# Filler matmuls to keep the tensor engine busy at three waits: before the row spectrum, before the first mode mixing, and before the first expert layer

A Trainium2 kernel in raw Bass, reviewed for correctness before it was run.

## The reference

~~~python
import numpy as np
import jax
import jax.numpy as jnp
def _softmax(x, axis=-1):
    return jax.nn.softmax(x, axis=axis)
def _gelu(x):
    return jax.nn.gelu(x, approximate=True)
def _silu(x):
    return jax.nn.silu(x)
def _sigmoid(x):
    return jax.nn.sigmoid(x)
def _layernorm(x, axis=-1, eps=1e-05):
    m = jnp.mean(x, axis=axis, keepdims=True)
    v = jnp.var(x, axis=axis, keepdims=True)
    return (x - m) / jnp.sqrt(v + eps)
def _scatter_add(tgt, idx, src, axis=0):
    return tgt.at[idx].add(src)
def _segment_sum(src, seg, n):
    return jax.ops.segment_sum(src, seg, n)
kernel_name = 'mk_metaformer_d2_conv_nchw128_r4_e8d652'
def setup_inputs(seed: int=0):
    np.random.seed(seed)
    _w = jnp.asarray
    def _rec_inputs():
        import jax
        import jax.numpy as jnp
        _gk = jax.random.key(seed)
        x = -7.109e-05 + 0.9999 * jax.random.normal(jax.random.fold_in(_gk, 1), (8, 32, 64, 64), jnp.float32)
        return x
    x = _rec_inputs()
    def _L0_conv_setup():
        import jax, jax.numpy as jnp
        import numpy as np
        B, CIN, COUT, H, W = (8, 32, 32, 64, 64)
        HM0, HM1 = (32, 32)
        W_SCALE = 1.0 / (CIN * COUT)
        key = jax.random.key(seed)
        kx, k1r, k1i, k2r, k2i = jax.random.split(key, 5)
        x = jax.random.normal(kx, (B, CIN, H, W), dtype=jnp.float32)
        w1_real = jax.random.normal(k1r, (CIN, COUT, HM0, HM1), dtype=jnp.float32) * W_SCALE
        w1_imag = jax.random.normal(k1i, (CIN, COUT, HM0, HM1), dtype=jnp.float32) * W_SCALE
        w2_real = jax.random.normal(k2r, (CIN, COUT, HM0, HM1), dtype=jnp.float32) * W_SCALE
        w2_imag = jax.random.normal(k2i, (CIN, COUT, HM0, HM1), dtype=jnp.float32) * W_SCALE
        return {'x': x, 'w1_real': w1_real, 'w1_imag': w1_imag, 'w2_real': w2_real, 'w2_imag': w2_imag}
    _L0_conv_all = _L0_conv_setup()
    _L0_conv_in = {k: v for k, v in _L0_conv_all.items() if k in ('w1_real', 'w1_imag', 'w2_real', 'w2_imag')}
    del _L0_conv_all
    def _L0_ffn_setup():
        import jax, jax.numpy as jnp
        import numpy as np
        B, S, D, E, H, O, K = (128, 512, 32, 16, 128, 32, 8)
        key = jax.random.key(seed)
        k0, k1, k2, k3 = jax.random.split(key, 4)
        x = jax.random.normal(k0, (B, S, D), dtype=jnp.float32)
        gate_w = jax.random.normal(k1, (E, D), dtype=jnp.float32) * (1.0 / np.sqrt(D))
        gate_b = jnp.zeros((E,), dtype=jnp.float32)
        weight1 = jax.random.uniform(k2, (E, D + 1, H), dtype=jnp.float32, minval=-1.0, maxval=1.0) * (1.0 / np.sqrt(D + 1))
        weight2 = jax.random.uniform(k3, (E, H + 1, O), dtype=jnp.float32, minval=-1.0, maxval=1.0) * (1.0 / np.sqrt(H + 1))
        return {'x': x, 'gate_w': gate_w, 'gate_b': gate_b, 'weight1': weight1, 'weight2': weight2}
    _L0_ffn_all = _L0_ffn_setup()
    _L0_ffn_in = {k: v for k, v in _L0_ffn_all.items() if k in ('gate_w', 'gate_b', 'weight1', 'weight2')}
    del _L0_ffn_all
    def _L1_conv_setup():
        import jax, jax.numpy as jnp
        import numpy as np
        import math
        C = 32
        KSIZE = 9
        PAD = KSIZE // 2
        def _conv1d(v, w, b):
            y = jax.lax.conv_general_dilated(v, w, window_strides=(1,), padding=[(PAD, PAD)], dimension_numbers=('NCH', 'OIH', 'NCH'))
            return y + b[None, :, None]
        def _sweep(x, w, b, axis, reverse):
            rows = jnp.moveaxis(x, axis, 0)
            if reverse:
                rows = rows[::-1]
            def step(prev, row):
                new = row + jax.nn.relu(_conv1d(prev, w, b))
                return (new, new)
            _, rest = jax.lax.scan(step, rows[0], rows[1:])
            out = jnp.concatenate([rows[:1], rest], axis=0)
            if reverse:
                out = out[::-1]
            return jnp.moveaxis(out, 0, axis)
        key = jax.random.key(seed)
        ks = jax.random.split(key, 9)
        B, H, W = (32, 18, 50)
        bound = math.sqrt(2.0 / (C * 9 * 5))
        x = jax.random.normal(ks[0], (B, C, H, W), dtype=jnp.float32)
        def wgt(k):
            return jax.random.uniform(k, (C, C, KSIZE), dtype=jnp.float32, minval=-bound, maxval=bound)
        def bia(k):
            return 0.01 * jax.random.normal(k, (C,), dtype=jnp.float32)
        return {'x': x, 'w_d': wgt(ks[1]), 'b_d': bia(ks[2]), 'w_u': wgt(ks[3]), 'b_u': bia(ks[4]), 'w_r': wgt(ks[5]), 'b_r': bia(ks[6]), 'w_l': wgt(ks[7]), 'b_l': bia(ks[8])}
    _L1_conv_all = _L1_conv_setup()
    _L1_conv_in = {k: v for k, v in _L1_conv_all.items() if k in ('w_d', 'b_d', 'w_u', 'b_u', 'w_r', 'b_r', 'w_l', 'b_l')}
    del _L1_conv_all
    def _L1_ffn_setup():
        import jax, jax.numpy as jnp
        import numpy as np
        B, S, D, E, H, O, K = (128, 512, 32, 16, 128, 32, 8)
        key = jax.random.key(seed)
        k0, k1, k2, k3 = jax.random.split(key, 4)
        x = jax.random.normal(k0, (B, S, D), dtype=jnp.float32)
        gate_w = jax.random.normal(k1, (E, D), dtype=jnp.float32) * (1.0 / np.sqrt(D))
        gate_b = jnp.zeros((E,), dtype=jnp.float32)
        weight1 = jax.random.uniform(k2, (E, D + 1, H), dtype=jnp.float32, minval=-1.0, maxval=1.0) * (1.0 / np.sqrt(D + 1))
        weight2 = jax.random.uniform(k3, (E, H + 1, O), dtype=jnp.float32, minval=-1.0, maxval=1.0) * (1.0 / np.sqrt(H + 1))
        return {'x': x, 'gate_w': gate_w, 'gate_b': gate_b, 'weight1': weight1, 'weight2': weight2}
    _L1_ffn_all = _L1_ffn_setup()
    _L1_ffn_in = {k: v for k, v in _L1_ffn_all.items() if k in ('gate_w', 'gate_b', 'weight1', 'weight2')}
    del _L1_ffn_all
    return {'x': x, 'L0_conv_w1_real': _L0_conv_in['w1_real'], 'L0_conv_w1_imag': _L0_conv_in['w1_imag'], 'L0_conv_w2_real': _L0_conv_in['w2_real'], 'L0_conv_w2_imag': _L0_conv_in['w2_imag'], 'L0_ffn_gate_w': _L0_ffn_in['gate_w'], 'L0_ffn_gate_b': _L0_ffn_in['gate_b'], 'L0_ffn_weight1': _L0_ffn_in['weight1'], 'L0_ffn_weight2': _L0_ffn_in['weight2'], 'L1_conv_w_d': _L1_conv_in['w_d'], 'L1_conv_b_d': _L1_conv_in['b_d'], 'L1_conv_w_u': _L1_conv_in['w_u'], 'L1_conv_b_u': _L1_conv_in['b_u'], 'L1_conv_w_r': _L1_conv_in['w_r'], 'L1_conv_b_r': _L1_conv_in['b_r'], 'L1_conv_w_l': _L1_conv_in['w_l'], 'L1_conv_b_l': _L1_conv_in['b_l'], 'L1_ffn_gate_w': _L1_ffn_in['gate_w'], 'L1_ffn_gate_b': _L1_ffn_in['gate_b'], 'L1_ffn_weight1': _L1_ffn_in['weight1'], 'L1_ffn_weight2': _L1_ffn_in['weight2']}
def reference(x, L0_conv_w1_real, L0_conv_w1_imag, L0_conv_w2_real, L0_conv_w2_imag, L0_ffn_gate_w, L0_ffn_gate_b, L0_ffn_weight1, L0_ffn_weight2, L1_conv_w_d, L1_conv_b_d, L1_conv_w_u, L1_conv_b_u, L1_conv_w_r, L1_conv_b_r, L1_conv_w_l, L1_conv_b_l, L1_ffn_gate_w, L1_ffn_gate_b, L1_ffn_weight1, L1_ffn_weight2):
    import jax
    import jax.numpy as jnp
    def _L0_conv_ref(x, w1_real, w1_imag, w2_real, w2_imag):
        import jax, jax.numpy as jnp
        import numpy as np
        B, CIN, COUT, H, W = (8, 32, 32, 64, 64)
        HM0, HM1 = (32, 32)
        W_SCALE = 1.0 / (CIN * COUT)
        b, cin, h, w = x.shape
        cout = w1_real.shape[1]
        hm0, hm1 = (w1_real.shape[2], w1_real.shape[3])
        xf = jnp.fft.rfft2(x, norm='forward')
        w1 = jax.lax.complex(w1_real, w1_imag)
        w2 = jax.lax.complex(w2_real, w2_imag)
        top = jnp.einsum('bixy,ioxy->boxy', xf[:, :, :hm0, :hm1], w1)
        bot = jnp.einsum('bixy,ioxy->boxy', xf[:, :, -hm0:, :hm1], w2)
        out_fft = jnp.zeros((b, cout, h, w // 2 + 1), dtype=xf.dtype)
        out_fft = out_fft.at[:, :, :hm0, :hm1].set(top)
        out_fft = out_fft.at[:, :, -hm0:, :hm1].set(bot)
        return jnp.fft.irfft2(out_fft, s=(h, w), norm='forward')
    def _L0_ffn_ref(x, gate_w, gate_b, weight1, weight2):
        import jax, jax.numpy as jnp
        import numpy as np
        B, S, D, E, H, O, K = (128, 512, 32, 16, 128, 32, 8)
        Bn, Sn, Dn = x.shape
        logits = jnp.einsum('bsd,ed->bse', x, gate_w) + gate_b
        probs = jax.nn.softmax(logits, axis=1)
        vals, idx = jax.lax.top_k(probs.transpose(0, 2, 1), K)
        topv = vals.transpose(0, 2, 1)
        topi = idx.transpose(0, 2, 1)
        flat_idx = topi.reshape(Bn, K * E)
        gathered = jnp.take_along_axis(x, flat_idx[:, :, None], axis=1)
        gathered = gathered.reshape(Bn, K, E, Dn)
        pooled = jnp.einsum('bked,bke->bed', gathered, topv)
        ones = jnp.ones((E, Bn, 1), dtype=x.dtype)
        h = jnp.concatenate([pooled.transpose(1, 0, 2), ones], axis=-1)
        h = jax.nn.gelu(jnp.einsum('ebd,edh->ebh', h, weight1), approximate=False)
        h = jnp.concatenate([h, ones], axis=-1)
        out = jnp.einsum('ebh,eho->ebo', h, weight2)
        out = out.transpose(1, 0, 2)
        weighted = jnp.einsum('beo,bke->bkeo', out, topv).reshape(Bn, K * E, O)
        outputs = jnp.zeros((Bn, Sn, O), dtype=x.dtype)
        outputs = outputs.at[jnp.arange(Bn)[:, None], flat_idx].add(weighted)
        return outputs
    def _L1_conv_ref(x, w_d, b_d, w_u, b_u, w_r, b_r, w_l, b_l):
        import jax, jax.numpy as jnp
        import numpy as np
        import math
        C = 32
        KSIZE = 9
        PAD = KSIZE // 2
        def _conv1d(v, w, b):
            y = jax.lax.conv_general_dilated(v, w, window_strides=(1,), padding=[(PAD, PAD)], dimension_numbers=('NCH', 'OIH', 'NCH'))
            return y + b[None, :, None]
        def _sweep(x, w, b, axis, reverse):
            rows = jnp.moveaxis(x, axis, 0)
            if reverse:
                rows = rows[::-1]
            def step(prev, row):
                new = row + jax.nn.relu(_conv1d(prev, w, b))
                return (new, new)
            _, rest = jax.lax.scan(step, rows[0], rows[1:])
            out = jnp.concatenate([rows[:1], rest], axis=0)
            if reverse:
                out = out[::-1]
            return jnp.moveaxis(out, 0, axis)
        out = _sweep(x, w_d, b_d, axis=2, reverse=False)
        out = _sweep(out, w_u, b_u, axis=2, reverse=True)
        out = _sweep(out, w_r, b_r, axis=3, reverse=False)
        out = _sweep(out, w_l, b_l, axis=3, reverse=True)
        return out
    def _L1_ffn_ref(x, gate_w, gate_b, weight1, weight2):
        import jax, jax.numpy as jnp
        import numpy as np
        B, S, D, E, H, O, K = (128, 512, 32, 16, 128, 32, 8)
        Bn, Sn, Dn = x.shape
        logits = jnp.einsum('bsd,ed->bse', x, gate_w) + gate_b
        probs = jax.nn.softmax(logits, axis=1)
        vals, idx = jax.lax.top_k(probs.transpose(0, 2, 1), K)
        topv = vals.transpose(0, 2, 1)
        topi = idx.transpose(0, 2, 1)
        flat_idx = topi.reshape(Bn, K * E)
        gathered = jnp.take_along_axis(x, flat_idx[:, :, None], axis=1)
        gathered = gathered.reshape(Bn, K, E, Dn)
        pooled = jnp.einsum('bked,bke->bed', gathered, topv)
        ones = jnp.ones((E, Bn, 1), dtype=x.dtype)
        h = jnp.concatenate([pooled.transpose(1, 0, 2), ones], axis=-1)
        h = jax.nn.gelu(jnp.einsum('ebd,edh->ebh', h, weight1), approximate=False)
        h = jnp.concatenate([h, ones], axis=-1)
        out = jnp.einsum('ebh,eho->ebo', h, weight2)
        out = out.transpose(1, 0, 2)
        weighted = jnp.einsum('beo,bke->bkeo', out, topv).reshape(Bn, K * E, O)
        outputs = jnp.zeros((Bn, Sn, O), dtype=x.dtype)
        outputs = outputs.at[jnp.arange(Bn)[:, None], flat_idx].add(weighted)
        return outputs
    def _gn(v, G=32, eps=1e-05):
        B_, C_, H_, W_ = v.shape
        g = v.reshape(B_, G, C_ // G, H_, W_)
        m = jnp.mean(g, axis=(2, 3, 4), keepdims=True)
        s = jnp.var(g, axis=(2, 3, 4), keepdims=True)
        return ((g - m) / jnp.sqrt(s + eps)).reshape(v.shape)
    def _ln_c(v, eps=1e-06):
        m = jnp.mean(v, axis=1, keepdims=True)
        s = jnp.var(v, axis=1, keepdims=True)
        return (v - m) / jnp.sqrt(s + eps)
    def _ln_t(v, eps=1e-05):
        m = jnp.mean(v, axis=-1, keepdims=True)
        s = jnp.var(v, axis=-1, keepdims=True)
        return (v - m) / jnp.sqrt(s + eps)
    def _to_tokens(v):
        B_, C_, H_, W_ = v.shape
        return v.reshape(B_, C_, H_ * W_).transpose(0, 2, 1)
    def _from_tokens(t, like):
        B_, C_, H_, W_ = like.shape
        return t.transpose(0, 2, 1).reshape(B_, C_, H_, W_)
    x = x + _L0_conv_ref(_ln_c(x), L0_conv_w1_real, L0_conv_w1_imag, L0_conv_w2_real, L0_conv_w2_imag)
    t = _to_tokens(x)
    t = t + _L0_ffn_ref(_ln_t(t), L0_ffn_gate_w, L0_ffn_gate_b, L0_ffn_weight1, L0_ffn_weight2)
    x = _from_tokens(t, x)
    x = x + _L1_conv_ref(_ln_c(x), L1_conv_w_d, L1_conv_b_d, L1_conv_w_u, L1_conv_b_u, L1_conv_w_r, L1_conv_b_r, L1_conv_w_l, L1_conv_b_l)
    t = _to_tokens(x)
    t = t + _L1_ffn_ref(_ln_t(t), L1_ffn_gate_w, L1_ffn_gate_b, L1_ffn_weight1, L1_ffn_weight2)
    x = _from_tokens(t, x)
    return x
_drawn_inputs = setup_inputs
def setup_inputs(seed=0):
    import zlib
    import numpy as np
    out = dict(_drawn_inputs(seed))
    spreads = {'L0_ffn_gate_b': (0.0, 0.8), 'L1_ffn_gate_b': (0.0, 0.1)}
    factors = {'L0_conv_w1_real': 8.0,
     'L0_conv_w1_imag': 8.0,
     'L0_conv_w2_real': 8.0,
     'L0_conv_w2_imag': 8.0,
     'L0_ffn_gate_w': 8.0,
     'L0_ffn_weight1': 8.0,
     'L0_ffn_weight2': 8.0,
     'L1_conv_b_d': 8.0,
     'L1_conv_b_u': 8.0,
     'L1_conv_b_r': 8.0,
     'L1_conv_b_l': 8.0,
     'L1_ffn_gate_w': 8.0,
     'L1_ffn_weight1': 8.0,
     'L1_ffn_weight2': 8.0}
    for name, (base, spread) in spreads.items():
        noise = np.random.default_rng([zlib.crc32(name.encode()), seed]).standard_normal(out[name].shape)
        drawn = base * np.exp(spread * noise) if base else spread * noise
        out[name] = jnp.asarray(drawn.astype(out[name].dtype))
    for name, factor in factors.items():
        out[name] = (out[name] * factor).astype(out[name].dtype)
    return out
~~~

## The kernel before

This version passed the check below.

Parts that the change does not touch are left out, as marked.

~~~python
from contextlib import ExitStack
import numpy as np
import concourse.bass as bass
from concourse import mybir
B, C, H, W = 8, 32, 64, 64
P = 128
BL, BH = P // C, B * C // P
TOK = H * W
KY = W // 2
NE, NHID = 16, 128
Q = 4
HO = H // Q
TAPS = 9
NT = TOK // P
BANK = 512
NW = 4
WRUN = W // NW
KYC = 4
NCH = KY // KYC
X8 = H // 2 // Q
WCOLS = 2 * X8 * KYC * 2 * C
NF = BH * TOK
LN_C_EPS, LN_T_EPS = (1e-6, 1e-6), 1e-5
MASKED = -3.0e38
F32 = mybir.dt.float32
BF16 = mybir.dt.bfloat16
ALU = mybir.AluOpType
ACT = mybir.ActivationFunctionType
AX_X = mybir.AxisListType.X
def build_kernel(nc, x_in, dft, wspec, conv_w, conv_b, gate_w, gate_b, w1, w2, b2, own, out):
    with ExitStack() as ctx:
        def sb(name, shape, dt=F32):
            return ctx.enter_context(nc.sbuf_tensor(name, shape, dt))
        def sem(name):
            return ctx.enter_context(nc.semaphore(name))
        RA, RB, RCD = sb("RA", [P, NF]), sb("RB", [P, NF]), sb("RCD", [P, 2 * NF])
        RC, RD = RCD[:, 0:NF], RCD[:, NF:2 * NF]
        RE = sb("RE", [P, 3 * WCOLS])
        PS = ctx.enter_context(nc.psum_tensor("PS", [P, 8, BANK], F32))
# ... lines 40 to 77 left out
        s_df, s_dr = sem("dft_h_full"), sem("dft_h_drained")
        s_if1, s_res = sem("image_full"), sem("residual_added")
        s_pr, s_lg = sem("projected"), sem("logits_scaled")
        s_ld, s_pm = sem("logits_drained"), sem("top8_of_quarter")
# ... lines 82 to 100 left out
        N_SET, N_PAR = 6, 7
# ... lines 102 to 105 left out
        XB = RB[:, :].rearrange("p (s x z r q b) -> p s x z r q b", s=2, x=X8, z=2 * KYC, r=2, q=Q)
        Z = RCD[:, :].rearrange("p (c x w n) -> p c x w n", c=NCH, x=X8, w=2)
        V = RA[:, :].rearrange("p (c x a r n) -> p c x a r n", c=NCH, x=X8, a=2, r=2)
        V_of_b = RA[:, :].rearrange("p (c m b) -> p c m b", c=NCH, b=B)
        WR = RE[:, :].rearrange("p (s a x y n) -> p s a x y n", s=3, a=2, x=X8, y=KYC)
        imtmp = RE[:, 0:2 * 1024].rearrange("p (s n) -> p s n", s=2)
        square = RE[:, 2 * WCOLS:3 * WCOLS].rearrange("p (s n) -> p s n", s=2)
        LT = RD[:, 0:TOK].rearrange("p (t h n) -> p t h n", h=BH, t=NT)
        L = (RB[:, 0:TOK], RC[:, 0:TOK])
        L2, E = RD[:, 0:TOK], RD[:, TOK:2 * TOK]
        WTOK = RE[:, 0:WCOLS].rearrange("p (t n) -> p t n", t=NT)
        XW = RD.rearrange("p (i b o v) -> p i b o v", i=Q, b=B, o=HO)
        XV = RE[:, 0:NF].rearrange("p (j b o v) -> p j b o v", j=Q, b=B, o=HO)
        XF = RB[:, :].rearrange("p (v j b o) -> p (v j) b o", v=HO, j=Q, b=B)
        CO = RD.rearrange("p (k i w t o) -> p k i w t o", k=NW, i=Q, w=WRUN, t=BH)
        X3 = RA[:, :].rearrange("p (k t i w o) -> p k t i w o", k=NW, t=BH, i=Q, w=WRUN)
        rowb = RE[:, NF:NF + 4 * P].rearrange("p (s b v) -> p s b v", s=4, b=B)
        def by_run(ap, k):
            return ap.rearrange("p (o i w) -> p i w o", o=HO, i=Q)[:, :, W - WRUN * (k + 1):W - WRUN * k, :]
        G_T1 = 0
        G_LT = (8, 12)
        LN0, EX0 = (0, 16), (8, 24)
        POOL_GROUPS = (1, 3, 5)
        LNS, EXS = (0, 13), (8, 21)
        def slot(j):
            return banks(2 * (j % 4), 2)
        def wait_drained(eng, j):
            eng.wait_ge(s_da, j // 2 + 1)
            if j >= 1:
                eng.wait_ge(s_dd, (j + 1) // 2)
        def wait_one_drained(eng, j):
            eng.wait_ge(s_dd if j % 2 else s_da, j // 2 + 1)
        def turn_slot(g):
            return banks(2 * (g % 2), 2)
        def dft_slot(g):
            return banks(4 + 2 * (g % 2), 2)
        def f1_pairs(g, i):
            o = RC.rearrange("p (t k r h) -> p t h r k", t=BH, k=KY, r=2)[:, g // 4, 16 * (g % 4):16 * (g % 4) + 16]
            return [(o, i.rearrange("p (h r k) -> p h r k", r=2, k=KY))]
        def t1_pairs(j):
            g = j - G_T1
            return [(RA[:, 1024 * g:1024 * g + 1024], slot(j))]
        def xb_pairs(c, bh):
            pairs = []
            for bl in range(BL):
                for q in range(Q):
                    i = PS[C * bl:C * bl + C, 2 * (c % 2) + bh, :].rearrange("p (z q r x) -> p q z r x", q=Q, r=2, x=X8)
                    o = XB[C * q:C * q + C, c % 2, :, :, :, q, bh * BL + bl].rearrange("p x z r -> p z r x")
                    pairs.append((o, i[:, q]))
            return pairs
        def z_bank(c, k):
            return RCD[:, 2048 * c + BANK * k:2048 * c + BANK * (k + 1)]
        def t2_pairs(c):
            pairs = []
            for bh in range(BH):
                o = RB[:, :].rearrange("p (t k b o) -> p t b k o", t=BH, k=KY, b=BL)[:, bh, :, KYC * c:KYC * c + KYC]
                i = turn_slot(c)[:, BANK * bh:BANK * (bh + 1)].rearrange("p (b y o) -> p b y o", b=BL, y=KYC)
                pairs.append((o, i))
            return pairs
        def if2_pairs(g):
            o = RD.rearrange("p (t h r k) -> p t k r h", t=BH, h=H, r=2)[:, g % 2, 8 * (g // 2):8 * (g // 2) + 8]
            return [(o, dft_slot(g).rearrange("p (k r h) -> p k r h", k=8, r=2))]
        def t3_pairs(g):
            return [(RB[:, 1024 * g:1024 * g + 1024], turn_slot(g))]
        def xw_pairs(g, i):
            i = i.rearrange("p (b o i v) -> p i b o v", b=BL, o=4, i=Q)
            return [(XW[:, k, :, 4 * (g % 4):4 * (g % 4) + 4, :].rearrange("p (b t) o v -> p t b o v", t=BH)[:, g // 4],
                     i[:, k]) for k in range(Q)]
        def ln_slot(g):
            return banks(2 * (g % 4), 2)
        def lt_pair(l, j):
            g = j - G_LT[l]
            if l == 0:
                return L[0][:, 1024 * g:1024 * g + 1024], slot(j)
            return by_run(L[1], g), slot(j).rearrange("p (i w o) -> p i w o", i=Q, w=WRUN)
        def part(x, l, g):
            if l == 0:
                return x[:, 1024 * g:1024 * g + 1024]
            return x.rearrange("p (h w) -> p h w", w=W)[:, :, W - WRUN * (g + 1):W - WRUN * g]
        CW = (E, RC[:, TOK:2 * TOK])
        def centred(l, g):
            return RB[:, 1024 * (7 - g):1024 * (8 - g)] if l else RA[:, 1024 * g:1024 * g + 1024]
        def row_count(s, t):
            return 127 * (s // 2) + 63 * (s % 2) + t + 1
        def row_at(image, s, q, u):
            if s % 2:
                q, u = HO - 1 - q, Q - 1 - u
            if image is XF:
                return XF[:, bass.ds(Q * q + u, 1)].rearrange("p a b o -> p (a b) o")
            qs = bass.ds(q, 1)
            if image is XW:
                return XW[:, u, :, qs, :].rearrange("p b o v -> p b (o v)")
            return XV[:, u, :, :, qs].rearrange("p b o v -> p b (o v)")
        SRC, DST = (XW, XW, XV, XF), (XW, XW, XF, XF)
        MOVED = (5, 5, 4, 2)
        def on_pool(n, m):
            return m == 3 or (m == 2 and n % 2 == 0)
        def wait_columns(eng, j):
            share = sum(on_pool(j, i) for i in range(Q))
            eng.wait_ge(s_ph[j], 16 * (Q * len(MOVED) - share))
            eng.wait_ge(s_php[j], 16 * share)
        def move_rows(eng, n, mine, sems):
            o1 = HO - sum(MOVED[:n])
            o0 = o1 - MOVED[n]
            eng.wait_ge(s_arc, 63 + 63 - Q * o0)
            for j in range(Q):
                for i in range(Q):
                    if mine(j, i):
                        eng.dma_start(XV[C * i:C * i + C, j, :, o0:o1, :],
                                      XW[C * j:C * j + C, i, :, o0:o1, :]).then_inc(sems[j], 16)
        def move_columns(eng, v0, v1, mine, done):
            k = NW - 1 - v0 // (HO // NW)
            w0 = Q * v0 % WRUN
            eng.wait_ge(s_arc, 3 * 63 + 63 - Q * v0)
            for i in range(Q):
                for bl in range(BL):
                    if mine(i, bl):
                        eng.dma_start(CO[C * bl:C * bl + C, k, i, w0:w0 + Q * (v1 - v0)],
                                      XF[C * i:C * i + C, Q * v0:Q * v1, BH * bl:BH * bl + BH, :]
                                      ).then_inc(done, 16)
        def add_conv(eng, k, bh, done):
            eng.tensor_tensor(X3[:, k, bh], CO[:, k, :, :, bh], by_run(RC[:, TOK * bh:TOK * (bh + 1)], k),
                              ALU.add).then_inc(done, 1)
        block = ctx.enter_context(nc.Block())
        @block.sync
        def _(sp):
            for g in range(8):
                sp.dma_start(RA[:, 1024 * g:1024 * g + 1024], x_in[:, 1024 * g:1024 * g + 1024]).then_inc(s_x[g], 16)
            for c in range(2):
                sp.dma_start(RE[:, WCOLS * c:WCOLS * (c + 1)], wspec[c]).then_inc(s_wc[c], 16)
            for o, i in ((conv_sb, conv_w), (convb_sb, conv_b), (gate_sb, gate_w), (gateb_sb, gate_b),
                         (w2_sb, w2), (b2_sb, b2), (own_sb, own)):
                sp.dma_start(o[:], i).then_inc(s_par, 16)
            sp.dma_start(w1_sb[:], w1[0]).then_inc(s_w1[0], 16)
            for c in range(2, NCH):
                if c == 2:
                    sp.wait_ge(s_sum, 8)
                else:
                    sp.wait_ge(s_mix, 4 * (c - 2))
                sp.dma_start(RE[:, WCOLS * (c % 3):WCOLS * (c % 3 + 1)], wspec[c]).then_inc(s_wc[c % 3], 16)
            sp.wait_ge(s_t0, NCH)
            sp.wait_ge(s_t1, NCH)
            sp.dma_start(RC, x_in).then_inc(s_xr, 16)
            sp.wait_ge(s_h, 1)
            sp.dma_start(w1_sb[:], w1[1]).then_inc(s_w1[1], 16)
            for n in range(len(MOVED)):
                move_rows(sp, n, lambda j, i: n < len(MOVED) - 1 or not on_pool(j, i), s_ph)
            for k in range(3):
                move_columns(sp, 12 - 4 * k, 16 - 4 * k, lambda i, bl: True, s_co[k])
            move_columns(sp, 2, 4, lambda i, bl: True, s_co[3])
            move_columns(sp, 0, 2, lambda i, bl: not on_pool(i, bl), s_co[3])
            for i in range(NW):
                sp.wait_ge(s_ad, 16 + 4 * (i + 1))
                sp.dma_start(out[:, 2048 * i:2048 * i + 2048], RA[:, 2048 * i:2048 * i + 2048]).then_inc(s_out, 16)
            sp.wait_ge(s_out, 16 * NW)
        @block.gpsimd
        def _(pool):
            pool.memset(RB[:, :], 0.0).then_inc(s_zero, 1)
            def squares(l):
                for g in POOL_GROUPS:
                    pool.wait_ge(s_xc, 8 * l + g + 1)
                    pool.wait_ge(s_sum, EX0[l] + g - 1)
                    xc = centred(l, g)
                    pool.tensor_tensor(square[:, 1, 0:1024], xc, xc, ALU.mult).then_inc(s_sqp, 1)
            squares(0)
            move_rows(pool, len(MOVED) - 1, on_pool, s_php)
            for k in range(NW - 1):
                pool.wait_ge(s_co[k], 16 * Q * BL)
                for bh in range(BH):
                    add_conv(pool, k, bh, s_x3)
            move_columns(pool, 0, 2, on_pool, s_cop)
            squares(1)
        @block.tensor
        def _(pe):
            def group(j, ins, rhs):
                for n, lhs in enumerate(ins):
                    if rhs is None:
                        m = pe.transpose(blk(slot(j), n), lhs, ident)
                    else:
                        m = pe.matmul(blk(slot(j), n), lhs, rhs, start=True, stop=True)
                m.then_inc(s_full, 1)
            def norm_tokens(ln, src, follow):
                def centre_group(g):
                    if ln == 0:
                        pe.wait_ge(s_x[g], 16)
                    else:
                        pe.wait_ge(s_ad, min(14 + g, 16))
                    if g >= 4:
                        pe.wait_ge(s_fd, 8 * ln + g - 3)
                    for n in range(8):
                        m = pe.matmul(blk(ln_slot(g), n), src(g, n), centre, start=True, stop=True)
                    m.then_inc(s_cen, 1)
                for g in range(4):
                    centre_group(g)
                for g in range(8):
                    pe.wait_ge(s_nrm, 8 * ln + g + 1)
                    follow(g).then_inc(s_ff, 1)
                    if 1 <= g < 5:
                        centre_group(g + 3)
            def keep_warm(bank, n):
                for _ in range(n):
                    pe.matmul(PS[:, bank, 0:P], warm[:, :], warm[:, :], start=True, stop=True)
            pe.wait_ge(s_set, N_SET)
            keep_warm(7, 24)
            pe.wait_ge(s_dft, 16)
            def dft_w(g):
                for n in range(8):
                    m = pe.matmul(blk(ln_slot(g), n), blk(RD, 8 * g + n), fwd_w, start=True, stop=True)
                return m
            norm_tokens(0, lambda g, n: blk(RA, 8 * g + n), dft_w)
            pe.wait_ge(s_fd, 8)
            pe.wait_ge(s_par, 16 * N_PAR)
            for l in range(2):
                m = pe.matmul(PS[:, 6 + l, 0:BL * NE], centre, gate_sb[:, l, :], start=True, stop=True)
            m.then_inc(s_gp, 1)
            for g in range(8):
                if g == 3:
                    pe.wait_ge(s_gpc, 1)
                if g >= 4:
                    wait_one_drained(pe, G_T1 + g - 4)
                group(G_T1 + g, [blk(RC, 8 * g + n) for n in range(8)], None)
            def spectrum(c):
                if c == 0:
                    wait_drained(pe, G_T1 + 7)
                if c >= 2:
                    pe.wait_ge(s_xbd, c - 1)
                    pe.wait_ge(s_xba, c - 1)
                for bh in range(BH):
                    for y in range(KYC):
                        m = pe.matmul(blk(PS[:, 2 * (c % 2) + bh, :], y), blk(RA, bh * KY + c * KYC + y), fwd_h,
                                      start=True, stop=True)
                m.then_inc(s_f2, 1)
            def mix(c):
                pe.wait_ge(s_xbd, c + 1)
                pe.wait_ge(s_xba, c + 1)
                pe.wait_ge(s_wc[c % 3], 16 * (c // 3 + 1))
                for k in range(4):
                    if c >= 1:
                        pe.wait_ge(s_md if k < 2 else s_ma, 2 * (c - 1) + k % 2 + 1)
                    for n in range(8):
                        x, y = divmod(8 * k + n, KYC)
                        for a in range(2):
                            o = PS[64 * a:64 * a + 64, 4 + k, :].rearrange("p (x w y o) -> p x y w o", x=2, w=2, y=KYC)
                            m = pe.matmul(o[:, x % 2, y],
                                          XB[:, c % 2, x, 2 * y + a].rearrange("p r q b -> p (r q b)"),
                                          WR[:, c % 3, a, x, y, :], start=True, stop=True)
                    m.then_inc(s_mix, 1)
            spectrum(0)
            for c in range(NCH):
                if c + 1 < NCH:
                    spectrum(c + 1)
                mix(c)
            for c in range(NCH):
                if c == 0:
                    pe.wait_ge(s_xbd, NCH)
                    pe.wait_ge(s_xba, NCH)
                pe.wait_ge(s_md, 2 * NCH if c else 2)
                pe.wait_ge(s_ma, 2 * NCH if c else 2)
                if c >= 2:
                    pe.wait_ge(s_comb, c - 1)
                    pe.wait_ge(s_tmp, c - 1)
                for w, s in ((0, s_t0), (1, s_t1)):
                    for x in range(X8):
                        m = pe.transpose(blk(banks(4 * (c % 2) + 2 * w, 2), x), Z[:, c, x, w], ident)
                    m.then_inc(s, 1)
            pe.wait_ge(s_comb, NCH)
            pe.wait_ge(s_tmp, NCH)
            def turn(g, ins):
                for n, lhs in enumerate(ins):
                    m = pe.transpose(blk(turn_slot(g), n), lhs, ident)
                m.then_inc(s_tf, 1)
            def turn_spectrum(c):
                if c >= 2:
                    pe.wait_ge(s_td, c - 1)
                turn(c, [V_of_b[:, c, :, b] for b in range(B)])
            def dft_h(g):
                pe.wait_ge(s_td, 2 * (g // 2) + 2)
                if g >= 2:
                    pe.wait_ge(s_dr, g - 1)
                for n in range(8):
                    m = pe.matmul(blk(dft_slot(g), n), blk(RB, KY * (g % 2) + 8 * (g // 2) + n), inv_h,
                                  start=True, stop=True)
                m.then_inc(s_df, 1)
            for c in range(4):
                turn_spectrum(c)
            for g in range(8):
                dft_h(g)
                if g % 2 and g < 5:
                    turn_spectrum(g + 3)
                    turn_spectrum(g + 4)
            def turn_image(g):
                if g == 0:
                    pe.wait_ge(s_dr, 7)
                if g == 4:
                    pe.wait_ge(s_dr, 8)
                pe.wait_ge(s_td, 8 + max(g - 1, 0))
                turn(g, [blk(RD, 8 * g + n) for n in range(8)])
            def dft_w_back(g):
                pe.wait_ge(s_td, 8 + g + 1)
                if g < 2:
                    pe.wait_ge(s_dr, 7 + g)
                else:
                    pe.wait_ge(s_res, g - 1)
                for n in range(8):
                    m = pe.matmul(blk(dft_slot(g), n), blk(RB, 8 * g + n), inv_w, start=True, stop=True)
                m.then_inc(s_if1, 1)
            turn_image(0)
            turn_image(1)
            for g in range(8):
                dft_w_back(g)
                if g + 2 < 8:
                    turn_image(g + 2)
            def experts(l):
                if l == 0:
                    pe.wait_ge(s_gpc, 3)
                    pe.wait_ge(s_res, 8)
                if l == 1:
                    pe.wait_ge(s_st, row_count(3, H - 1))
                for g in range(8):
                    if l == 1:
                        if g < 6:
                            pe.wait_ge(s_x3, 2 * (g // 2) + 2)
                        else:
                            pe.wait_ge(s_x3d, 2)
                    if g >= 2:
                        pe.wait_ge(s_xc, 8 * l + g - 1)
                    for n in range(8):
                        t, bh = 8 * (g // 2) + n, g % 2
                        src = blk(RC, bh * NT + t) if l == 0 else blk(RA, 8 * g + n)
                        m = pe.matmul(PS[:, 4 * (g % 2) + n // 2, 192 * (n % 2):192 * (n % 2) + 192], src,
                                      proj[:, l, :], start=True, stop=True)
                    m.then_inc(s_pr, 1)
                for g in range(4):
                    pe.wait_ge(s_lg, 8 * l + 2 * g + 2)
                    if g % 2 == 0:
                        pe.wait_ge(s_xc, 8 * l + 7 + g // 2)
                    group(G_LT[l] + g, [LT[:, 8 * g + n].rearrange("p h n -> p (h n)") for n in range(8)], None)
                pe.wait_ge(s_ld, 4 * l + 4)
                keep_warm(0, 110)
                pe.wait_ge(s_rs, l + 1)
                pe.transpose(PS[0:1, 6, 0:P], rsum[:, :], ident).then_inc(s_rt, 1)
                def pool_tokens(g):
                    pe.wait_ge(s_wtd, 4 * l + g + 1)
                    for t in range(8 * g, 8 * g + 8):
                        for bh in range(BH):
                            m = pe.matmul(PS[:, 4 + bh, 0:P], blk(centred(l, 2 * (t // 8) + bh), t % 8), WTOK[:, t, :],
                                          start=(t == 0), stop=(t == NT - 1))
                    return m
                for g in range(4):
                    pe.wait_ge(s_ord if l else s_msk, g + 1)
                    if g >= 2:
                        pe.wait_ge(s_wtd, 4 * l + g - 1)
                    for n in range(8):
                        m = pe.transpose(blk(banks(2 * (g % 2), 2), n), blk(CW[l], 8 * g + n), ident)
                    m.then_inc(s_wt, 1)
                    if g == 1:
                        pe.wait_ge(s_rr, l + 1)
                        pe.matmul(PS[0:C, 7, 0:P], ones[:, :], rs_row[:, :], start=True, stop=True).then_inc(s_rb, 1)
                    if g >= 1:
                        pool_tokens(g - 1)
                pool_tokens(3).then_inc(s_pl, 1)
                keep_warm(3, 16)
                pe.wait_ge(s_pc, l + 1)
                pe.wait_ge(s_w1[l], 16)
                for e in range(NE):
                    m = pe.matmul(PS[:, 6, B * e:B * e + B], w1_sb[:, e, :], pooled[:, :, e], start=True, stop=True)
                m.then_inc(s_h, 1)
                keep_warm(3, 8)
                pe.wait_ge(s_g, l + 1)
                for e in range(NE):
                    m = pe.matmul(PS[0:C, 7, B * e:B * e + B], w2_sb[:, l, e, :], hid[:, e, :], start=True, stop=True)
                m.then_inc(s_o, 1)
                keep_warm(3, 8)
                pe.wait_ge(s_ob, l + 1)
                pe.transpose(PS[:, 4, 0:C], eout[:, :, :].rearrange("p b e -> p (b e)"),
                             ident[0:C, 0:C]).then_inc(s_ot, 1)
                keep_warm(3, 10)
                pe.wait_ge(s_os, l + 1)
                for k in range(16):
                    if k >= 4:
                        pe.wait_ge(s_ad, 16 * l + k - 3)
                    if l == 0:
                        bh, ch = divmod(k, 8)
                    else:
                        ch, bh = divmod(k, 2)
                    rhs = CW[l][:, ch * BANK:(ch + 1) * BANK]
                    pe.matmul(PS[:, 4 + k % 4, :], espread[:, BL * bh:BL * bh + BL, :].rearrange("p b o -> p (b o)"), rhs,
                              start=True, stop=True).then_inc(s_sc, 1)
            experts(0)
            def turn_rows(g):
                for n in range(8):
                    bl, hb = divmod(n, 2)
                    m = pe.transpose(blk(ln_slot(g), n), blk(RA, 8 * g + BL * hb + bl), ident)
                return m
            norm_tokens(1, lambda g, n: RC[:, 1024 * g + BANK * (n // Q) + n % Q:1024 * g + BANK * (n // Q + 1):Q],
                        turn_rows)
            pe.wait_ge(s_fd, 16)
            for s in range(4):
                def step(q, u):
                    pe.wait_ge(s_st, row_count(s, Q * q + u - 1))
                    for d in range(3):
                        m = pe.matmul(PS[:, u % 2, 0:P].rearrange("p (b v) -> p b v", b=B), conv_sb[:, s, d, :],
                                      state[:, (u + 1 + s) % 2, :, d:d + HO], start=(d == 0), stop=(d == 2))
                    m.then_inc(s_cv, 1)
                    for _ in range(4):
                        pe.matmul(PS[:, 2, 0:P], warm[:, :], warm[:, :], start=True, stop=True)
                for u in range(1, Q):
                    step(0, u)
                with pe.Fori(1, HO) as q:
                    for u in range(Q):
                        step(q, u)
            experts(1)
        @block.scalar
        def _(act):
            act.dma_start(dft_sb[:], dft).then_inc(s_dft, 16)
            def root(n, first, width, eps):
                act.wait_ge(s_sum, n + 1)
                act.activation(std[:, first:first + width], sums[:, first:first + width], ACT.Sqrt, bias=eps,
                               scale=1.0 / C).then_inc(s_std, 1)
            def norm_tokens(ln, pairs):
                def drain_follower(g):
                    act.wait_ge(s_ff, 8 * ln + g + 1)
                    for o, i in pairs(g, ln_slot(g)):
                        m = act.copy(o, i)
                    m.then_inc(s_fd, 1)
                for g in range(8):
                    if g == 4:
                        drain_follower(0)
                    if g >= 4:
                        drain_follower(g - 3)
                    act.wait_ge(s_cen, 8 * ln + g + 1)
                    if LN0[ln] + g >= 2:
                        act.wait_ge(s_sum, LN0[ln] + g - 1)
                    act.activation(square[:, g % 2, 0:1024], ln_slot(g), ACT.Square).then_inc(s_sq, 1)
                    if g >= 1:
                        root(LN0[ln] + g - 1, 32 * (g - 1), 32, eps_sb[:, 0:1])
                root(LN0[ln] + 7, 224, 32, eps_sb[:, 0:1])
                for g in range(5, 8):
                    drain_follower(g)
            def drain(j, pairs):
                act.wait_ge(s_full, j + 1)
                for o, i in pairs(j):
                    m = act.copy(o, i)
                m.then_inc(s_da, 1)
            act.wait_ge(s_set, N_SET)
            norm_tokens(0, f1_pairs)
            for j in range(G_T1, G_T1 + 8, 2):
                drain(j, t1_pairs)
            def spread(c):
                act.wait_ge(s_f2, c + 1)
                if c == 0:
                    act.wait_ge(s_zero, 1)
                if c >= 2:
                    act.wait_ge(s_mix, 4 * (c - 1))
                for o, i in xb_pairs(c, 1):
                    m = act.copy(o, i)
                m.then_inc(s_xba, 1)
            spread(0)
            for c in range(NCH):
                if c + 1 < NCH:
                    spread(c + 1)
                for k in (2, 3):
                    act.wait_ge(s_mix, 4 * c + k + 1)
                    act.copy(z_bank(c, k), PS[:, 4 + k, :]).then_inc(s_ma, 1)
            for c in range(NCH):
                act.wait_ge(s_t1, c + 1)
                if c >= 2:
                    act.wait_ge(s_comb, c - 1)
                act.copy(imtmp[:, c % 2, :], banks(4 * (c % 2) + 2, 2)).then_inc(s_tmp, 1)
            for first, pairs in ((0, t2_pairs), (8, t3_pairs)):
                for g in range(8):
                    act.wait_ge(s_tf, first + g + 1)
                    for o, i in pairs(g):
                        m = act.copy(o, i)
                    m.then_inc(s_td, 1)
            def experts(l):
                for g in range(8):
                    act.wait_ge(s_pr, 8 * l + g + 1)
                    xc = PS[:, 4 * (g % 2):4 * (g % 2) + 4, 0:384].rearrange("p k (j n) -> p k j n", j=2)[:, :, :, 0:P]
                    t0, bh = 8 * (g // 2), g % 2
                    raw = PS[:, 4 * (g % 2):4 * (g % 2) + 4, 0:384].rearrange("p k (j n) -> p k j n", j=2)[:, :, :, P:]
                    act.copy(LT[:, t0:t0 + 8, bh, :].rearrange("p (k j) n -> p k j n", j=2), raw)
                    if g not in POOL_GROUPS:
                        act.wait_ge(s_sum, EX0[l] + g - 1)
                        act.activation(square[:, g % 2, 0:1024].rearrange("p (k j n) -> p k j n", k=4, j=2), xc,
                                       ACT.Square).then_inc(s_sq, 1)
                    act.copy(centred(l, g).rearrange("p (k j n) -> p k j n", k=4, j=2), xc).then_inc(s_xc, 1)
                    if g >= 1:
                        root(EX0[l] + g - 1, 32 * (g - 1), 32, eps_sb[:, 1:2])
                root(EX0[l] + 7, 224, 32, eps_sb[:, 1:2])
                for j in range(G_LT[l], G_LT[l] + 4):
                    act.wait_ge(s_full, j + 1)
                    o, i = lt_pair(l, j)
                    act.activation(o, i, ACT.Identity, bias=gateb_sb[:, l:l + 1]).then_inc(s_ld, 1)
                act.wait_ge(s_nm, l + 1)
                act.activation(E, L[l], ACT.Exp, bias=negmax[:, :], accum_out=expsum[:, :]).then_inc(s_exp, 1)
                if l == 1:
                    for k in range(NW):
                        act.wait_ge(s_msk, 4 + k + 1)
                        act.copy(CW[1][:, 1024 * k:1024 * k + 1024].rearrange("p (i w o) -> p i w o", i=Q, w=WRUN),
                                 by_run(E, k)).then_inc(s_ord, 1)
                act.wait_ge(s_rt, l + 1)
                act.copy(rs_row[:, :], PS[0:1, 6, 0:P]).then_inc(s_rr, 1)
                act.wait_ge(s_rb, l + 1)
                act.copy(rs_rep[:, :], PS[0:C, 7, 0:P]).then_inc(s_rp, 1)
                act.wait_ge(s_h, l + 1)
                act.activation(hid[:, :, :].rearrange("p e b -> p (e b)"), PS[:, 6, 0:P], ACT.Gelu).then_inc(s_g, 1)
            act.wait_ge(s_par, 16 * N_PAR)
            experts(0)
            norm_tokens(1, xw_pairs)
            for s in range(4):
                def fetch(s, q, u):
                    act.activation(rowb[:, u], row_at(SRC[s], s, q, u), ACT.Identity,
                                   bias=convb_sb[:, s:s + 1]).then_inc(s_row, 1)
                def archive(q, u):
                    act.copy(row_at(DST[s], s, q, u), state[:, (u + s) % 2, :, 1:1 + HO]).then_inc(s_arc, 1)
# ... lines 622 to 649 left out
        def _(dve):
# ... lines 651 to 690 left out
            dve.tensor_copy(proj[:, :, P:], PS[:, 6:8, 0:BL * NE]).then_inc(s_gpc, 1)
            for j in range(G_T1 + 1, G_T1 + 8, 2):
                drain(j, t1_pairs)
            def spread(c):
# ... lines 695 to 725 left out
            for g in range(8):
                dve.wait_ge(s_if1, g + 1)
                x1 = RC[:, 1024 * g:1024 * g + 1024]
                dve.tensor_tensor(x1, dft_slot(g), x1, ALU.add).then_inc(s_res, 1)
            def experts(l):
                def total(g):
# ... lines 732 to 854 left out
def kernel(**inputs):
# ... lines 856 to 862 left out
    conv_b = np.stack([np.tile(a[f"L1_conv_b_{s}"], Q) for s in "durl"], 1)
# ... lines 864 to 867 left out
    gate_b = np.stack([np.tile(a[f"L{l}_ffn_gate_b"], B) for l in range(2)], 1)
# ... lines 869 to 876 left out
    args = [nc.dram_tensor(k, v.shape, F32, kind="ExternalInput").ap() for k, v in arrays.items()]
    args.append(nc.dram_tensor("out", (P, NF), F32, kind="ExternalOutput").ap())
# ... lines 879 to 884 left out
~~~

## The change

The tensor engine sits idle at three hand-overs, and idle time lets its clock drop back to half rate. The change fills those gaps with short runs of the existing `keep_warm` matmuls, each aimed at a PSUM bank the pipeline is not using at that point. Where a bank is still being emptied, a partial drain wait goes in front of the filler. The full wait stays in place behind it, so real work begins on the same condition as before.

~~~diff
--- before.py
+++ after.py
@@ -325,8 +325,10 @@
                     wait_one_drained(pe, G_T1 + g - 4)
                 group(G_T1 + g, [blk(RC, 8 * g + n) for n in range(8)], None)
             def spectrum(c):
                 if c == 0:
+                    wait_one_drained(pe, G_T1 + 4)
+                    keep_warm(0, 20)
                     wait_drained(pe, G_T1 + 7)
                 if c >= 2:
                     pe.wait_ge(s_xbd, c - 1)
                     pe.wait_ge(s_xba, c - 1)
@@ -353,8 +355,10 @@
             spectrum(0)
             for c in range(NCH):
                 if c + 1 < NCH:
                     spectrum(c + 1)
+                if c == 0:
+                    keep_warm(7, 30)
                 mix(c)
             for c in range(NCH):
                 if c == 0:
                     pe.wait_ge(s_xbd, NCH)
@@ -417,8 +421,10 @@
                     turn_image(g + 2)
             def experts(l):
                 if l == 0:
                     pe.wait_ge(s_gpc, 3)
+                    pe.wait_ge(s_res, 6)
+                    keep_warm(4, 16)
                     pe.wait_ge(s_res, 8)
                 if l == 1:
                     pe.wait_ge(s_st, row_count(3, H - 1))
                 for g in range(8):
~~~

## The check

The check is the build for the chip, then a run in the instruction-level simulator with its race detector on. The run must end, and the outputs must be finite and agree with the reference within bounds. The ways it can end:

A. it passes
B. a data race: two accesses to the same memory (SBUF, PSUM or DRAM) that nothing orders, a PSUM bank conflict among them
C. a semaphore race: a wait that different increments can meet, or an increment or clear that is not ordered with a wait and can change what the wait sees
D. deadlock or hang: instructions wait on each other for ever, whether the build finds the cycle, the simulator stops, or the run times out
E. NaN or inf turns up in an output or on the way
F. wrong values: finite, but they differ from the reference by more than the check allows
G. a read of memory that was never written or still holds another tile's data, or an access out of bounds
H. the build refuses the kernel: no space, an operand or instruction that the hardware rules do not allow, or a check of the builder such as low-precision accumulation
I. the chip stops the program with an error

## The review, before the run

The change adds only PE matmuls and PE waits. Each `keep_warm(bank, n)` writes `PS[:, bank, 0:P]` with `start=True`, so it overwrites 128 columns. It also clears the written bits of the whole bank, as the Trainium skill's PSUM page states. For each site the question is who last wrote the bank, who still reads it, and what orders that read before the filler.

**Site 1, `keep_warm(0, 20)` in `spectrum(0)`.**
- `slot(j)` is `banks(2 * (j % 4), 2)`, so bank 0 holds groups 0 and 4.
- `wait_one_drained(pe, G_T1 + 4)` with `G_T1 = 0` waits for `s_da >= 3`.
- ACT drains j = 0, 2, 4, 6 with one increment each, so 3 means group 4 is out.
- The remaining drains touch banks 2-3 (j=5), 4-5 (j=6) and 6-7 (j=7).
- The spectrum then overwrites bank 0 in PE order, and readers wait on `s_f2`. Safe.

**Site 2, `keep_warm(7, 30)` before `mix(0)`.**
- Bank 7 last held group 7, drained by DVE.
- `wait_drained(pe, G_T1 + 7)` required `s_da >= 4` and `s_dd >= 4`; DVE drains 1, 3, 5, 7, so group 7 is out.
- The gate copy out of banks 6-7 comes earlier in the DVE stream.
- The spreads read banks 0-3 only.
- `mix(0)` writes bank 7 at k = 3 with `start=True`, and its reader waits on `s_mix`. Safe.

**Site 3, `keep_warm(4, 16)` in `experts(0)`.**
- Just before, PE ran `dft_w_back(0..7)` into `dft_slot(g)`, which is `banks(4 + 2 * (g % 2), 2)`.
- Even g lands in banks 4-5 and odd g in banks 6-7. Bank 4 therefore holds g = 0, 2, 4 and finally 6.
- DVE reads with `dve.tensor_tensor(x1, dft_slot(g), x1, ALU.add).then_inc(s_res, 1)`. Value g+1 means group g has been read.
- The new `pe.wait_ge(s_res, 6)` proves that groups 0 to 5 are read. Group 6 needs `s_res >= 7`.
- The wait adds nothing, because `dft_w_back(7)` already waited for `s_res >= g - 1`, which is 6.
- The filler may therefore write `PS[:, 4, 0:128]` while DVE still has to read group 6, or is reading it. `pe.wait_ge(s_res, 8)` comes only after the filler.

Other possible orderings for site 3:
- `s_td` concerns ACT drains of the turn slots in banks 0-3, so it does not help.
- `s_if1` runs from PE to DVE, the wrong direction.
- `pe.wait_ge(s_gpc, 3)` would help only if a later `s_gpc` increment followed the residual loop on DVE. Two increments are in omitted lines. The separate `s_res` 8 wait suggests they come earlier, with the building of `proj`.

Timing may hide the damage. When `s_res` reaches 6, DVE can start its 1024-column add for group 6 while PE does the eight matmuls of group 7. The add may finish before the filler lands, but that is only timing. If it does not, `RC[:, 6144:6272]` gets the filler product instead of the inverse transform. PE writing and DVE reading one bank at once is also a PSUM collision.

**Other checks.**
- Deadlock: each new wait is weaker than a wait already standing after it on the same semaphore, so no cycle is added.
- Semaphores: `s_da` is raised only by ACT in order, and the visible `s_res` increments come only from the DVE loop. No new increments are added.
- Uninitialised reads: `warm` is already used after `s_set`.
- Build: same matmul form as the existing `keep_warm` calls, with banks 0, 7 and 4 all in range.
- Accumulation: no group is open in these banks.

The place that deserves least trust is the pair `pe.wait_ge(s_res, 6)` and `keep_warm(4, 16)`. Either bank 6 after `s_res >= 6` would still conflict with group 7, or bank 4 needs 7; banks 0-3 would be the free choice.

Chances: A 6%, B 87%, C 1%, D 1%, E 0.5%, F 3%, G 0.5%, H 0.5%, I 0.5%.

Forecast: B

## The result

The version failed with a data race.

~~~text
PsumBankConflict: PSUM bank conflict (core 0): DVE READ(PS) and the earlier PE WRITE(PS) both use PSUM bank 4, partitions 0-31, and nothing orders them: the earlier instruction is PE instruction #1231 and engine DVE is only synchronized with PE instructions through #1220. Two engines may not access one 2048-byte PSUM bank within the same 32-partition quadrant at the same time, reads included and whether or not their bytes overlap (here partitions 0-127 on PE and 0-127 on DVE): the bank is one single-ported RAM per partition and the hardware does not arbitrate. On trn2 the NEFF runs to completion and NRT reports TRAINIUM_NC_ERROR_TYPE_PSUM_COLLISION (NRT_EXEC_COMPLETED_WITH_ERR, code 1004), a colliding read can return corrupted data and a colliding Activation or DVE write is mostly dropped; measured for every pairing of a PE write, an Activation read or write and a DVE read or write in one block, clean across quadrants and across banks. Order the two with a semaphore wait, or put them on different banks. (neuron-cc's scheduler fences such pairs, in a pass concourse does not run; Tile serializes the accesses to each PSUM bank.)
Prior Instruction I-1689 :  PE Matmult out=[dt.float32@PS_set+2048:[[4096, 128], [1, 128]]] in=[dt.bfloat16@warm_set:[[128, 128], [1, 128]], dt.bfloat16@warm_set:[[128, 128], [1, 128]]] start_tensor_calc=True stop_tensor_calc=True tile_size=(128, 128) tile_position=(0, 0) 
Current Instruction I-4253 : DVE TensorTensor wait:S[image_full]>=7 out=[dt.float32@RCD_set+6144:[[16384, 128], [1, 1024]]] in=[dt.float32@PS_set+2048:[[4096, 128], [1, 1024]], dt.float32@RCD_set+6144:[[16384, 128], [1, 1024]]] op=AluOpType.add  update:S[residual_added]++1
~~~

## The repair

A later version passed the same check. Against the failing version:

~~~diff
--- before.py
+++ after.py
@@ -417,19 +417,19 @@
             turn_image(1)
             for g in range(8):
                 dft_w_back(g)
                 if g + 2 < 8:
                     turn_image(g + 2)
             def experts(l):
                 if l == 0:
                     pe.wait_ge(s_gpc, 3)
                     pe.wait_ge(s_res, 6)
-                    keep_warm(4, 16)
+                    keep_warm(0, 16)
                     pe.wait_ge(s_res, 8)
                 if l == 1:
                     pe.wait_ge(s_st, row_count(3, H - 1))
                 for g in range(8):
                     if l == 1:
                         if g < 6:
                             pe.wait_ge(s_x3, 2 * (g // 2) + 2)
                         else:
                             pe.wait_ge(s_x3d, 2)
~~~

## Why

**The fault.** The third filler site in `experts` writes a PSUM bank that DVE has not finished reading.

In PE code order, `dft_w_back(6)` writes `dft_slot(6)`. That slot is `banks(4 + 2 * (g % 2), 2)` with g = 6, so banks 4 and 5. `dft_w_back(7)` then writes banks 6 and 7. `experts(0)` follows with these lines:

- `pe.wait_ge(s_gpc, 3)`
- `pe.wait_ge(s_res, 6)`
- `keep_warm(4, 16)`
- `pe.wait_ge(s_res, 8)`

DVE reads each slot with `dve.tensor_tensor(x1, dft_slot(g), x1, ALU.add).then_inc(s_res, 1)`. The count is g + 1 once group g has been read, so `s_res` at 6 covers groups 0 to 5. The read of group 6 out of bank 4 is proved only at 7, and the wait for 8 comes after the filler.

The wait for 6 adds no order. `dft_w_back(7)` has already executed `pe.wait_ge(s_res, g - 1)` with g = 7, which is also 6.

**How the message follows.** The DVE instruction waits for `S[image_full]>=7`, which is g + 1 with g = 6. It writes at 6144 = 1024 * 6 in `RCD_set` and reads at 2048 = 4 * 512 in `PS_set`, the start of bank 4.

The PE instruction writes 128 columns at `PS_set+2048`, with `warm_set` for both operands. Among the printed lines only `keep_warm(4, 16)` does that. Counted without the waits, PE's matmuls and transposes reach #1220 at the last one of `dft_w_back(6)`, so #1231 is the third of the filler's 16 matmuls.

DVE's only link to PE here is the wait for `image_full`. That is raised by the last matmul of `dft_w_back(6)`, which fits "only synchronized with PE instructions through #1220". The filler comes after that matmul, so nothing orders it against the read in either direction.

**The repair.** One line does it: `keep_warm(4, 16)` becomes `keep_warm(0, 16)`. Bank 0 has no pending reader at that point:

- Its last writer is `turn_image(6)`, through `turn_slot(g)`.
- `dft_w_back(7)` waits for `s_td` at 8 + 7 + 1 = 16. ACT raises `s_td` once per group in two loops of 8, so every turned group has been drained.
- The next user is the projection for g = 0. PE itself writes it into banks 0 to 3 after the filler, and ACT reads it only after `s_pr`.
- The residual adds still outstanding read banks 4 to 7.

This cures the fault: no bank is shared while a read is pending. The repaired version passed.

`pe.wait_ge(s_res, 6)` stays and plays no part; 6 is already implied. `pe.wait_ge(s_res, 8)` protects the projection, which reads `RC` and from g = 1 writes banks 4 to 7.

The other two fillers, `keep_warm(0, 20)` and `keep_warm(7, 30)`, are the same in both versions and passed in the repaired one.

Keeping bank 4 and waiting for `s_res` at 7 should also order the pair (not run).

**Not settled.** The message names the PE write as the earlier access, but the run stopped on ordering and compared no outputs. Whether the sum for group 6 was already wrong in the simulator is not shown. Whether the fillers raise the PE clock is not shown either.

## On a chip

Yes, it could do harm. By the tool message and the Trainium skill's PSUM page, a PE write that overlaps a DVE read in one bank and quadrant raises `PSUM_COLLISION` (status 1004) and can corrupt the read. By the code, a filler landing before the read would put its own product into the first 128 columns of group 6's sum; no chip run is shown.

## The review in hindsight

The review was right in letter, site and cause. The deciding step mapped even groups to banks 4 and 5 and turned the count into a group: "Group 6 needs `s_res >= 7`." It then noted that the wait for 6 "adds nothing", because `dft_w_back(7)` had already made it. It also looked for another ordering through `s_td`, `s_if1` and `s_gpc` and found none.

Its remark that "banks 0-3 would be the free choice" agrees with the repair, though it gave no count for it. The supporting fact is the wait for `s_td` at 16 in `dft_w_back(7)`.

One small slip: it said `RC[:, 6144:6272]` "gets the filler product instead of the inverse transform". The instruction adds the bank to `x1`, so those columns would hold the old `x1` plus the filler product.

## What to carry to other kernels

Treat a filler matmul as a real write to its PSUM bank: find the last group placed there and require the reader's count that covers that very group. With two alternating slots, a count that frees one slot can leave the other still being read. A new wait that an earlier wait on the same engine already implies orders nothing new. Prefer a bank whose drains have all been waited for.
